# A change to a kernel

A Trainium2 kernel in raw Bass. Each change is traced through the code before it is run; then its result is given, and at the end why.

## The inputs

From the reference program:

~~~python
kernel_name = 'mk_adaln_attn_ffn_d2_seqx_r8_2ad019'
~~~

The reference program's inputs, by name, type and shape:

~~~text
x: float32 [4, 256, 256]
fside_BxSxS_0: float32 [4, 256, 256]
cond_512: float32 [4, 64]
L0_cond_w: float32 [256]
L0_cond_u: float32 [256]
L0_attn_Wq: float32 [256, 2048]
L0_attn_Wk: float32 [256, 2048]
L0_attn_Wv: float32 [256, 2048]
L0_attn_Ww: float32 [256, 2048]
L0_attn_cq: float32 [2048, 4]
L0_attn_ck: float32 [2048, 4]
L0_attn_cv: float32 [2048, 4]
L0_attn_Wf1: float32 [256, 128]
L0_attn_Wf2: float32 [128, 2048]
L0_attn_Wb: float32 [256, 16]
L0_attn_Wg1: float32 [256, 128]
L0_attn_Wg2: float32 [128, 2048]
L0_attn_bg2: float32 [2048]
L0_attn_norm_w: float32 [128]
L0_attn_Wo: float32 [2048, 256]
L0_cond2_w: float32 [256]
L0_cond2_u: float32 [256]
L0_ffn_gate_w: float32 [8, 256]
L0_ffn_w1: float32 [8, 512, 256]
L0_ffn_w2: float32 [8, 256, 512]
L0_ffn_w3: float32 [8, 512, 256]
L1_cond_w: float32 [256]
L1_cond_u: float32 [256]
L1_attn_wq: float32 [256, 256]
L1_attn_wk: float32 [256, 64]
L1_attn_wv: float32 [256, 64]
L1_attn_wo: float32 [256, 256]
L1_cond2_w: float32 [256]
L1_cond2_u: float32 [256]
L1_ffn_ln_w: float32 [256]
L1_ffn_ff_ln_w: float32 [256]
L1_ffn_wq: float32 [256, 2048]
L1_ffn_wk: float32 [256, 512]
L1_ffn_wv: float32 [256, 512]
L1_ffn_wo: float32 [2048, 256]
L1_ffn_gate_w: float32 [256, 8]
L1_ffn_w1: float32 [8, 256, 896]
L1_ffn_w3: float32 [8, 256, 896]
L1_ffn_w2: float32 [8, 896, 256]
~~~

## The kernel

This version passes the check below. Parts that the changes do not touch are left out, as marked.

~~~python
from contextlib import ExitStack
import numpy as np
import concourse.bass as bass
from concourse import mybir
F32 = mybir.dt.float32
F32R = mybir.dt.float32r
ALU = mybir.AluOpType
ACT = mybir.ActivationFunctionType
AX = mybir.AxisListType.X
P = 128
B, T, C, TD = 4, 256, 256, 64
N = B * T
CT = C // P
NT = N // P
HN = N // 2
NCOND = 4
GH, GK, LEVELS, KW = 16, 2, 8, 4
G_W = dict(q=0, k=256, v=512, w=768, f=1024, g=1152, o=1280, conv=1536, bg=1548)
G_COLS = 1552
BIG = 1e30
K_ID, K_MASK, K_CAUSAL = 0, 128, 128 + LEVELS * 128
K_COS1 = K_CAUSAL + 384
K_SIN1, K_COS2, K_SIN2 = K_COS1 + T, K_COS1 + 2 * T, K_COS1 + 3 * T
K_ROT1 = K_COS1 + 4 * T
K_ROT2 = K_ROT1 + P
K_RANK = K_ROT2 + P
K_COLS = K_RANK + 8
# ... lines 28 to 55 left out
def over_batches(ap, n=B):
    return ap.unsqueeze(1).broadcast_to([ap.shape[0], n, ap.shape[1]])
def build(nc, a):
    with ExitStack() as ctx:
        env = shared(nc, ctx)
# ... lines 61 to 71 left out
def shared(nc, ctx):
    keep = lambda name, cols: ctx.enter_context(nc.sbuf_tensor(name, [P, cols], F32))
    return dict(
        xT=keep("xT", CT * N),
        hT=keep("hT", CT * N),
        const=keep("const", K_COLS),
# ... lines 78 to 82 left out
        ps=ctx.enter_context(nc.psum_tensor("ps", [P, 8, 512], F32)),
# ... lines 84 to 86 left out
    xT, const, vec, hT, ones, eps, tf, dec = (env[k] for k in ("xT", "const", "vec", "hT", "ones", "eps", "tf", "dec"))
    with ExitStack() as ctx:
        s = Signals(nc, ctx, env, f"cond{i}")
        sb = lambda name, cols: ctx.enter_context(nc.sbuf_tensor(f"{name}_c{i}", [P, cols], F32))
# ... lines 91 to 102 left out
        by_batch = lambda ap: ap.rearrange("p (c b t) -> p c b t", c=CT, b=B)
        first = i == 0
# ... lines 105 to 219 left out
def slot_attention(nc, a, env):
    xT, const, vec, hT, ones, eps, ps = (env[k] for k in ("xT", "const", "vec", "hT", "ones", "eps", "ps"))
    SCALE = float(P) ** -0.5
    ident = const[:, K_ID:K_ID + P]
# ... lines 224 to 227 left out
    with ExitStack() as ctx:
        s = Signals(nc, ctx, env, "gsa")
        sb = lambda name, cols, dt=F32: ctx.enter_context(nc.sbuf_tensor(name, [P, cols], dt))
        wt = sb("wt", G_W["o"])
        wo = sb("wo", C)
# ... lines 233 to 253 left out
        stat = sb("stat", 3 * NT)
# ... lines 255 to 261 left out
        pair = lambda j: ps[:, 2 * j:2 * j + 2, :].rearrange("p a b -> p (a b)")
        by_batch = lambda ap: ap.rearrange("p (b t) -> p b t", b=B)
        packs = a["gsa"]
# ... lines 265 to 271 left out
        PROJ_PAIR = dict(w=3, k=3, q=3, v=1, f=3, g=1)
# ... lines 273 to 302 left out
        def _(pe):
            mm = nc.tensor.matmul
# ... lines 305 to 308 left out
            def project(f, j):
                name = PROJ[j]
                bank = 2 * PROJ_PAIR[name]
                if j == 0:
                    pe.wait_ge(s("proj_weights"), 16 * f + 16)
                else:
                    pe.wait_ge(s("proj_out"), NPROJ * f + min(j, {"v": 1, "f": 3, "g": 4}.get(name, j)))
                for half in range(2):
                    if name in "fg":
                        base = (name == "g") * N
                        last = mm(ps[:, bank + half, :], wt[:, G_W[name]:G_W[name] + P],
                                  low[:, base + half * HN:base + (half + 1) * HN], start=True, stop=True)
                    else:
                        for kt in range(CT):
                            last = mm(ps[:, bank + half, :], wt[:, G_W[name] + kt * P:G_W[name] + (kt + 1) * P],
                                      hT[:, kt * N + half * HN:kt * N + (half + 1) * HN], start=kt == 0, stop=kt == CT - 1)
                last.then_inc(s("proj"), 1)
# ... lines 326 to 332 left out
            def out(h, ct):
                if ct:
                    pe.wait_ge(s("x_added"), CT * h + ct)
                else:
                    pe.wait_ge(s("o_gated"), h + 1)
                    pe.wait_ge(s("out_weights"), 16 * h + 16)
                for half in range(2):
                    last = mm(ps[:, 6 + half, :], wo[:, ct * P:(ct + 1) * P], o[:, half * HN:(half + 1) * HN],
                              start=True, stop=True)
                last.then_inc(s("y_out"), 1)
# ... lines 343 to 359 left out
            def head(h, p, before, more):
# ... lines 361 to 375 left out
                def turn(l):
                    n = LEVELS * h + l
                    pe.wait_ge(s("writes"), n + 1)
                    if l >= 2:
                        pe.wait_ge(s("writes_t"), n - 1)
                    else:
                        pe.wait_ge(s("kq"), h + 1)
                    for i, tile in enumerate(range(NT) if l < LEVELS - 1 else range(0, NT, 2)):
                        c = l * N + tile * P
                        last = nc.tensor.transpose(ps[:, 2 * (l % 2) + i // 4, (i % 4) * P:(i % 4 + 1) * P], writes[:, c:c + P], ident)
                    last.then_inc(s("writes_t_ps"), 1)
# ... lines 387 to 459 left out
                def collect(l):
                    pe.wait_ge(s("aw_pairs"), LEVELS * h + l + 1)
                    c = (l % 2) * HN
                    if l < LEVELS - 1:
                        for i in range(NT):
                            dst = halves(ps[:, 6 + i // 4, (i % 4) * P:(i % 4 + 1) * P], l)[1]
# ... lines 466 to 489 left out
        def _(act):
# ... lines 491 to 497 left out
            def take(f, p, name):
                j = PROJ.index(name)
                src = pair(PROJ_PAIR[name])
# ... lines 501 to 629 left out
        def _(dve):
# ... lines 631 to 662 left out
            def add_out(h, ct):
                dve.wait_ge(s("y_out"), CT * h + ct + 1)
                x = xT[:, ct * N:(ct + 1) * N]
                v.tensor_tensor(x, x, pair(3), ALU.add).then_inc(s("x_added"), 1)
# ... lines 667 to 673 left out
            def head(h, p, before, more):
                def masked(l, products):
# ... lines 676 to 758 left out
def rmsnorm(nc, env, dst, col):
    vec, hT, ones, eps, ps = (env[k] for k in ("vec", "hT", "ones", "eps", "ps"))
    with ExitStack() as ctx:
# ... lines 762 to 766 left out
        def _(act):
            nc.scalar.activation(square[:, :], hT[:, :], ACT.Square).then_inc(s("square"), 1)
            act.wait_ge(s("sum"), 1)
            nc.scalar.activation(rnorm[:, :], ps[:, 0:2, :].rearrange("p a b -> p (a b)"), ACT.Ln, bias=eps[:, 1:2],
                                 scale=1.0 / C).then_inc(s("log"), 1)
# ... lines 772 to 789 left out
def moe(nc, a, env, layer):
    xT, const, vec, hT, ps = (env[k] for k in ("xT", "const", "vec", "hT", "ps"))
    packs = a[f"moe{layer}"]
    NE = 8
    NI = a[f"moe{layer}"].shape[0] // NE
# ... lines 795 to 799 left out
    with ExitStack() as ctx:
        sb = lambda name, cols: ctx.enter_context(nc.sbuf_tensor(f"{name}_moe{layer}", [P, cols], F32))
        acc = sb("acc", NT * C)
        if layer:
            rmsnorm(nc, env, acc, V_FFLN)
            src = acc
        else:
            src = hT
# ... lines 808 to 827 left out
        def _(sp):
            for slot in range(2):
                sp.dma_start(chunks[:, slot * CHUNK:(slot + 1) * CHUNK], packs[slot]).then_inc(s(f"chunk{slot}"), 16)
            with sp.Fori(0, NE * NI // 2 - 1) as i:
                for slot in range(2):
                    sp.wait_ge(s("split"), 2 * i + slot + 1)
                    nxt = packs[bass.ds(2 * i + slot + 2, 1)].rearrange("o p n -> p (o n)")
# ... lines 835 to 841 left out
        def _(pe):
            mm = nc.tensor.matmul
# ... lines 844 to 848 left out
            pe.sem_inc(s("y_ps"), 1)
# ... lines 850 to 880 left out
            ident = const[:, K_ID:K_ID + P]
# ... lines 882 to 895 left out
        def _(act):
            def split(e, slot, it):
                place = slot * NI + it
# ... lines 899 to 923 left out
        def _(pool):
            def split(e, slot, it):
                place = slot * NI + it
# ... lines 927 to 935 left out
        def _(dve):
# ... lines 937 to 943 left out
            each = lambda t: t[:, :].unsqueeze(2).broadcast_to([P, NT, NE])
# ... lines 945 to 960 left out
            def sparse_gate(scores, top, gate, n):
# ... lines 962 to 966 left out
                v.tensor_copy(st["index"][:, :], st[top][:, :]).then_inc(s("exp_in"), 1)
                dve.wait_ge(s("exp"), n)
# ... lines 969 to 972 left out
            if layer:
# ... lines 974 to 976 left out
                dve.wait_ge(s("exp"), 1)
# ... lines 978 to 990 left out
            with dve.Fori(0, NE // 2) as i:
                for slot in range(2):
                    e = 2 * i + slot
                    v.tensor_copy(mine[:, slot * NT:(slot + 1) * NT], comb[:, bass.ds(e * NT, NT)]).then_inc(s("mine"), 1)
                    for u in range(UNITS):
                        half, it = divmod(u, NI)
                        dve.wait_ge(s("silu"), UNITS * e + u + 1)
                        dve.wait_ge(s("up3_ps"), UNITS * e + u + 1)
                        c = slice(it * N + half * HN, it * N + (half + 1) * HN)
                        full = silu[:, (u % 2) * HN:(u % 2 + 1) * HN]
                        v.tensor_tensor(full, full, ps[:, 2 + u % 2, :], ALU.mult).then_inc(s("up_free"), 1)
                        if u == 0:
                            dve.wait_ge(s("y_ps"), NT * e + 1)
                        dve.wait_ge(s("up_free"), UNITS * e + u + 3)
                        v.tensor_copy(hid_high[:, c], full).then_inc(s("hid_high"), 1)
                        dve.wait_ge(s("hid_high"), UNITS * e + u + 1)
                        v.tensor_tensor(hid_low[:, c], full, hid_high[:, c], ALU.subtract).then_inc(s("hidden"), 1)
                    dve.wait_ge(s("mine"), e + 1)
                    for n in range(NT):
                        dve.wait_ge(s("y_ps"), NT * e + n + 2)
                        dve.wait_ge(s("y_free"), NT * e + n + 4)
                        tile = acc[:, n * C:(n + 1) * C]
                        c = slot * NT + n
                        v.scalar_tensor_tensor(tile, ps[:, 4 + n % 4, 0:C], mine[:, c:c + 1], tile, ALU.mult,
                                               ALU.add).then_inc(s("y_free"), 1)
            if layer:
                dve.wait_ge(s("y_ps"), NT * NE + 1)
                v.tensor_tensor(xT[:, :], xT[:, :], hT[:, :], ALU.add).then_inc(s("streams"), 1)
                dve.wait_ge(s("turned"), 1)
                dve.wait_ge(s("y_free"), NT * NE + 4)
                v.tensor_tensor(acc[:, :], acc[:, :], ps[:, 0:4, :].rearrange("p a b -> p (a b)"), ALU.add).then_inc(s("final"), 1)
                dve.wait_ge(s("final"), 1)
            else:
                dve.wait_ge(s("turned"), 1)
# ... lines 1025 to 1075 stand in the diff
    SCALE = float(HD) ** -0.5
    with ExitStack() as ctx:
        s = Signals(nc, ctx, env, "a1")
        sb = lambda name, cols: ctx.enter_context(nc.sbuf_tensor(name, [P, cols], F32))
        wkv = sb("wkv", 4 * P)
        wq = sb("wq", 4 * 2 * P)
        wo = sb("wo1", 4 * C)
        kT = sb("kT", N)
        qT = sb("qT", 4 * N)
        plain = sb("plain", 2 * N)
        spin = sb("spin", N)
        values = sb("values", N)
        probs = sb("probs", BUFS * 4 * SEG)
        probs_t = sb("probs_t", 2 * 4 * SEG)
        stat = sb("stat1", BUFS * 24)
        oT = sb("oT", 4 * N)
        block = ctx.enter_context(nc.Block())
        flat = lambda ap: ap.rearrange("p a b -> p (a b)")
        by_batch = lambda ap: ap.rearrange("p (b t) -> p b t", b=B)
        packs = a["att1"].rearrange("t p n -> p t n")
        ident = const[:, K_ID:K_ID + P]
        @block.sync
        def _(sp):
            sp.dma_start(wkv[:, :], a["att1_kv"]).then_inc(s("kv_weights"), 16)
            sp.dma_start(wq[:, :].rearrange("p (t n) -> p t n", t=4), packs[:, :, 0:2 * P]).then_inc(s("q_weights"), 16)
            sp.dma_start(wo[:, :].rearrange("p (t n) -> p t n", t=4), packs[:, :, 2 * P:2 * P + C]).then_inc(s("o_weights"), 16)
        @block.tensor
        def _(pe):
            mm = nc.tensor.matmul
            def project(r):
                if r == 0:
                    w = wkv[:, 0:2 * P]
                else:
                    w = wq[:, (r - 1) * 2 * P:r * 2 * P]
                    pe.wait_ge(s("q_weights"), 16)
                if r >= 2:
                    pe.wait_ge(s("plain"), r - 1)
                for half in range(2):
                    for kt in range(CT):
                        last = mm(ps[:, 4 * (r % 2) + half, :], w[:, kt * P:(kt + 1) * P],
                                  hT[:, kt * N + half * HN:kt * N + (half + 1) * HN], start=kt == 0, stop=kt == CT - 1)
                last.then_inc(s("plain_ps"), 1)
            def rotate(r):
                pe.wait_ge(s("plain"), r + 1)
                if r == 1:
                    pe.wait_ge(s("values"), 1)
                if r >= 2:
                    pe.wait_ge(s("roped"), r - 1)
                for half in range(2):
                    last = mm(ps[:, 4 * (r % 2) + 2 + half, :], const[:, K_ROT1:K_ROT1 + P],
                              plain[:, (r % 2) * N + half * HN:(r % 2) * N + (half + 1) * HN], start=True, stop=True)
                last.then_inc(s("rotated_ps"), 1)
# ... lines 1128 to 1133 left out
            last.then_inc(s("values_ps"), 1)
# ... lines 1135 to 1138 left out
            def scores(g):
                t, b = divmod(g, B)
                if g == 0:
                    pe.wait_ge(s("roped"), ROPES)
                else:
                    pe.wait_ge(s("masked"), g)
                for u in range(4):
                    rows = slice(32 * u, 32 * u + HD)
                    for q, (c, k) in enumerate(((0, P), (P, 2 * P))):
                        last = mm(ps[:, u, c:c + k], qT[rows, t * N + b * T + q * P:t * N + b * T + (q + 1) * P],
                                  kT[rows, b * T:b * T + k], start=True, stop=True)
                last.then_inc(s("scores_ps"), 1)
            def turn(g):
                pe.wait_ge(s("probs"), g + 1)
                if g:
                    pe.wait_ge(s("probs_t"), g)
                for piece in range(3):
                    for u in range(4):
                        c = (g % BUFS * 4 + u) * SEG + piece * P
                        last = nc.tensor.transpose(ps[:, 4 + piece, u * P:(u + 1) * P], probs[:, c:c + P], ident)
                last.then_inc(s("turned"), 1)
            def weigh(g):
                b = g % B
                pe.wait_ge(s("probs_t"), g + 1)
                if g:
                    pe.wait_ge(s("o"), g)
                for u in range(4):
                    rows = slice(32 * u, 32 * (u + 1))
                    for piece, (tile, q) in enumerate(((0, 0), (0, 1), (1, 1))):
                        c = (g % 2) * 4 * SEG + (piece * 4 + u) * P
                        last = mm(ps[rows, 7, q * P:(q + 1) * P], values[:, (2 * b + tile) * P + 32 * u:(2 * b + tile) * P + 32 * (u + 1)],
                                  probs_t[:, c:c + P], start=piece < 2, stop=piece != 1, skip_group_check=True)
                last.then_inc(s("o_ps"), 1)
            def out(first, stop):
                for ct in range(CT):
                    for half in range(2):
                        for t in range(first, stop):
                            last = mm(ps[:, 2 * ct + half, :], wo[:, t * C + ct * P:t * C + (ct + 1) * P],
                                      oT[:, t * N + half * HN:t * N + (half + 1) * HN], start=t == 0, stop=t == 3,
                                      skip_group_check=True)
                return last
# ... lines 1180 to 1195 left out
        def buffers(g):
            p = probs[:, g % BUFS * 4 * SEG:(g % BUFS + 1) * 4 * SEG].rearrange("p (u k) -> p u k", u=4)
            stats = [stat[:, (g % BUFS * 3 + i) * 8:(g % BUFS * 3 + i + 1) * 8] for i in range(3)]
            return p, (p[:, :, 0:P], p[:, :, P:SEG]), *stats
        @block.scalar
        def _(act):
            A = nc.scalar.activation
            def take_plain(r):
                act.wait_ge(s("plain_ps"), r + 1)
                if r >= 2:
                    act.wait_ge(s("roped"), r - 1)
                A(plain[:, (r % 2) * N:(r % 2 + 1) * N], flat(ps[:, 4 * (r % 2):4 * (r % 2) + 2, :]), ACT.Copy).then_inc(s("plain"), 1)
            take_plain(0)
            act.wait_ge(s("values_ps"), 1)
            A(values[:, :], flat(ps[:, 6:8, :]), ACT.Copy).then_inc(s("values"), 1)
            for r in range(1, ROPES):
                take_plain(r)
            for n in range(NG + 2):
                if n < NG:
                    p, parts, top, total, inverse = buffers(n)
                    act.wait_ge(s("minus_max"), n + 1)
                    for part in range(2):
                        for u in range(4):
                            c = 4 * part + u
                            last = A(parts[part][:, u, :], parts[part][:, u, :], ACT.Exp, bias=top[:, c:c + 1],
                                     accum_out=total[:, c:c + 1])
                    last.then_inc(s("exp"), 1)
                if 1 <= n <= NG:
                    g = n - 1
                    act.wait_ge(s("turned"), g + 1)
                    if g >= 2:
                        act.wait_ge(s("o_ps"), g - 1)
                    A(probs_t[:, (g % 2) * 4 * SEG:(g % 2 + 1) * 4 * SEG], flat(ps[:, 4:7, :]), ACT.Copy).then_inc(s("probs_t"), 1)
                if n >= 2:
                    g = n - 2
                    t, b = divmod(g, B)
                    act.wait_ge(s("o_ps"), g + 1)
                    A(oT[:, t * N + b * T:t * N + (b + 1) * T], ps[:, 7, 0:T], ACT.Copy).then_inc(s("o"), 1)
        @block.vector
        def _(dve):
            v = nc.vector
            cos, sin = (over_batches(const[:, k:k + T]) for k in (K_COS1, K_SIN1))
            for r in range(ROPES):
                dst = kT[:, :] if r == 0 else qT[:, (r - 1) * N:r * N]
                dve.wait_ge(s("plain"), r + 1)
                v.tensor_tensor(by_batch(dst), by_batch(plain[:, (r % 2) * N:(r % 2 + 1) * N]), cos, ALU.mult).then_inc(s("cos"), 1)
                dve.wait_ge(s("rotated_ps"), r + 1)
                if r:
                    dve.wait_ge(s("roped"), r)
                rotated = flat(ps[:, 4 * (r % 2) + 2:4 * (r % 2) + 4, :])
                v.tensor_tensor(by_batch(spin[:, :]), by_batch(rotated), sin, ALU.mult).then_inc(s("sin"), 1)
                dve.wait_ge(s("cos"), r + 1)
                dve.wait_ge(s("sin"), r + 1)
                v.tensor_tensor(dst, dst, spin[:, :], ALU.add).then_inc(s("roped"), 1)
            mask = const[:, K_CAUSAL:K_CAUSAL + SEG].unsqueeze(1).broadcast_to([P, 4, SEG])
            each = lambda ap, part: ap[:, 4 * part:4 * part + 4].unsqueeze(2).broadcast_to([P, 4, P * (part + 1)])
            for n in range(NG + 1):
                if n < NG:
                    p, parts, top, total, inverse = buffers(n)
                    dve.wait_ge(s("scores_ps"), n + 1)
                    if n >= BUFS:
                        dve.wait_ge(s("turned"), n - BUFS + 1)
                    v.scalar_tensor_tensor(p, ps[:, 0:4, 0:SEG], SCALE, mask, ALU.mult, ALU.add).then_inc(s("masked"), 1)
                    dve.wait_ge(s("masked"), n + 1)
                    v.tensor_reduce(top[:, 0:4], parts[0], AX, ALU.max)
                    v.tensor_reduce(top[:, 4:8], parts[1], AX, ALU.max).then_inc(s("max"), 1)
                    dve.wait_ge(s("max"), n + 1)
                    v.tensor_scalar(top, top, -1.0, None, ALU.mult).then_inc(s("minus_max"), 1)
                if n:
                    g = n - 1
                    p, parts, top, total, inverse = buffers(g)
                    dve.wait_ge(s("exp"), g + 1)
                    v.reciprocal(inverse, total).then_inc(s("inverse"), 1)
                    dve.wait_ge(s("inverse"), g + 1)
                    v.tensor_tensor(parts[0], parts[0], each(inverse, 0), ALU.mult)
                    v.tensor_tensor(parts[1], parts[1], each(inverse, 1), ALU.mult).then_inc(s("probs"), 1)
            dve.wait_ge(s("y_ps"), 1)
            v.tensor_tensor(xT[:, :], xT[:, :], flat(ps[:, 0:4, :]), ALU.add).then_inc(s("x_added"), 1)
# ... lines 1274 to 1428 stand in the diff
    i = np.arange(P)
    for l in range(LEVELS):
        k[:, K_MASK + l * P:K_MASK + (l + 1) * P] = ((i[:, None] >> (l + 1)) == (i[None] >> (l + 1))) & ((i[:, None] >> l) % 2 == 0) & ((i[None] >> l) % 2 == 1)
    k[:, K_RANK:K_RANK + 8] = np.arange(8, 0, -1)
    later = (i[None] > i[:, None]) * -BIG
    k[:, K_CAUSAL:K_CAUSAL + P] = later
    k[:, K_CAUSAL + 2 * P:K_CAUSAL + 3 * P] = later
    t = np.arange(T, dtype=np.float32)
    hd = 16
    f = (np.float32(1.0) / np.float32(10000.0) ** (np.arange(0, hd, 2, dtype=np.float32) / np.float32(hd))).astype(np.float32)
    ang = np.tile((t[:, None] * f[None]).astype(np.float32), (1, 2)).T
    for g in range(4):
        k[32 * g:32 * g + hd, K_COS1:K_COS1 + T] = np.cos(ang)
        k[32 * g:32 * g + hd, K_SIN1:K_SIN1 + T] = np.sin(ang)
        for d in range(hd):
            src, sign = (d + 8, -1) if d < 8 else (d - 8, 1)
            k[32 * g + src, K_ROT1 + 32 * g + d] = sign
    f = (np.float32(1000000.0) ** (-np.arange(0, P, 2, dtype=np.float32) / np.float32(P))).astype(np.float32)
    ang = np.repeat((t[:, None] * f[None]).astype(np.float32), 2, axis=1).T
    k[:, K_COS2:K_COS2 + T] = np.cos(ang)
    k[:, K_SIN2:K_SIN2 + T] = np.sin(ang)
    for d in range(0, P, 2):
        k[d + 1, K_ROT2 + d] = -1
        k[d, K_ROT2 + d + 1] = 1
    return k
def rows(w):
    return w.reshape(-1, P, w.shape[-1]).transpose(1, 0, 2)
def flat_rows(w):
    return rows(w).reshape(P, -1)
def layout(inp):
    g = lambda name: np.asarray(inp[name])
    out = {}
    out["xT"] = flat_rows(g("x").reshape(N, C).T)
# ... lines 1462 to 1467 stand in the diff
        vec[:, V_U + 2 * i:V_U + 2 * i + 2] = g(name + "_u").reshape(CT, P).T
    vec[:, V_NORM] = g("L0_attn_norm_w")
    vec[:, V_LN:V_LN + 2] = g("L1_ffn_ln_w").reshape(CT, P).T
    vec[:, V_FFLN:V_FFLN + 2] = g("L1_ffn_ff_ln_w").reshape(CT, P).T
    vec[:, V_GATE0:V_GATE0 + 16] = flat_rows(g("L0_ffn_gate_w").T)
    vec[:, V_GATE1:V_GATE1 + 16] = flat_rows(g("L1_ffn_gate_w"))
    out["vec"] = vec
    out["low_w"] = np.concatenate([flat_rows(g("L0_attn_" + name)) for name in ("Wf1", "Wg1", "Wb")], axis=1)
    gsa = np.zeros((GH, P, G_COLS), np.float32)
    for h in range(GH):
        c = slice(h * P, (h + 1) * P)
        for key, name in (("q", "Wq"), ("k", "Wk"), ("v", "Wv"), ("w", "Ww")):
            gsa[h, :, G_W[key]:G_W[key] + 2 * P] = flat_rows(g("L0_attn_" + name)[:, c])
        gsa[h, :, G_W["f"]:G_W["f"] + P] = g("L0_attn_Wf2")[:, c]
        gsa[h, :, G_W["g"]:G_W["g"] + P] = g("L0_attn_Wg2")[:, c]
        gsa[h, :, G_W["o"]:G_W["o"] + C] = g("L0_attn_Wo")[c]
        for j, name in enumerate(("cq", "ck", "cv")):
            gsa[h, :, G_W["conv"] + 4 * j:G_W["conv"] + 4 * j + 4] = g("L0_attn_" + name)[c]
# ... lines 1486 to 1489 left out
def layout_rest(g, out):
    kv = np.zeros((P, 4 * P), np.float32)
    for kt in range(CT):
        for h in range(4):
            c = kt * P + 32 * h
            kv[:, c:c + 16] = g("L1_attn_wk")[kt * P:(kt + 1) * P, 16 * h:16 * h + 16]
            kv[:, 2 * P + c:2 * P + c + 16] = g("L1_attn_wv")[kt * P:(kt + 1) * P, 16 * h:16 * h + 16]
    out["att1_kv"] = kv
# ... lines 1498 to 1506 left out
    for kv in range(4):
        c = slice(kv * P, (kv + 1) * P)
        heads = [slice(h * P, (h + 1) * P) for h in range(4 * kv, 4 * kv + 4)]
# ... lines 1510 to 1529 left out
~~~

## The check

Each version is built for the chip and then run in the instruction-level simulator with its race detector on. The run must end, and the outputs must be finite and agree with the reference within bounds. A version can fail by a data race, a semaphore race, a deadlock, NaN or inf, wrong values, a read of memory that it has not written, or a refusal by the build. The simulator fills memory that was never written with NaN and refuses most reads of bytes that still belong to an earlier tile. The race detector takes semaphore waits and drains, with what follows from them, as order. Queue order serves between TensorE's matmuls and transposes, except in the row-tile case below; on another engine it does not order a compute instruction's write after an earlier compute instruction's read, whatever the distance. It also counts as data races, when nothing orders them, two engines on one PSUM bank and 32-partition quadrant, reads included; two matmuls from different row tiles of one tiling mode into one bank and quadrant; and two Pool instructions in which different Q7 cores both read or both write the same 16 partitions, the cores being counted from each operand's start partition. A wait on an engine's compute instruction covers its earlier compute instructions. Most reads of SBUF or PSUM bytes last written under another tensor's name are refused, padding included.

## Change 1, to the kernel above

~~~diff
--- before.py
+++ after.py
@@ -1025,51 +1025,6 @@
                 v.tensor_tensor(xT[:, :], xT[:, :], ps[:, 0:4, :].rearrange("p a b -> p (a b)"), ALU.add).then_inc(s("final"), 1)
                 dve.wait_ge(s("final"), 1)
 SEG = 3 * P
-def softmax_groups(nc, dve, s, first_group, count, env, probs, stat, scale):
-    const, ps = env["const"], env["ps"]
-    v = nc.vector
-    mask = const[:, K_CAUSAL:K_CAUSAL + SEG].unsqueeze(1).broadcast_to([P, 4, SEG])
-    each = lambda ap, part: ap[:, 4 * part:4 * part + 4].unsqueeze(2).broadcast_to([P, 4, P * (part + 1)])
-    for n in range(count + 1):
-        if n < count:
-            g = first_group + n
-            p, parts, top, total, inverse = softmax_buffers(probs, stat, n % 2)
-            dve.wait_ge(s("scores_ps"), g + 1)
-            v.scalar_tensor_tensor(p, ps[:, 0:4, 0:SEG], scale, mask, ALU.mult, ALU.add).then_inc(s("masked"), 1)
-            dve.wait_ge(s("masked"), g + 2)
-            v.tensor_reduce(top[:, 0:4], parts[0], AX, ALU.max)
-            v.tensor_reduce(top[:, 4:8], parts[1], AX, ALU.max).then_inc(s("max"), 1)
-            dve.wait_ge(s("max"), g + 1)
-            v.tensor_scalar(top, top, -1.0, None, ALU.mult).then_inc(s("minus_max"), 1)
-        if n:
-            g = first_group + n - 1
-            p, parts, top, total, inverse = softmax_buffers(probs, stat, (n - 1) % 2)
-            dve.wait_ge(s("exp"), g + 1)
-            v.reciprocal(inverse, total).then_inc(s("inverse"), 1)
-            dve.wait_ge(s("inverse"), g + 1)
-            v.tensor_tensor(parts[0], parts[0], each(inverse, 0), ALU.mult)
-            v.tensor_tensor(parts[1], parts[1], each(inverse, 1), ALU.mult).then_inc(s("probs"), 1)
-def softmax_buffers(probs, stat, buf):
-    p = probs[:, buf * 4 * SEG:(buf + 1) * 4 * SEG].rearrange("p (u k) -> p u k", u=4)
-    stats = [stat[:, (buf * 3 + i) * 8:(buf * 3 + i + 1) * 8] for i in range(3)]
-    return p, (p[:, :, 0:P], p[:, :, P:SEG]), *stats
-def softmax_exp(nc, act, s, g, buf, probs, stat):
-    p, parts, top, total, inverse = softmax_buffers(probs, stat, buf)
-    act.wait_ge(s("minus_max"), g + 1)
-    for part in range(2):
-        for u in range(4):
-            c = 4 * part + u
-            last = nc.scalar.activation(parts[part][:, u, :], parts[part][:, u, :], ACT.Exp, bias=top[:, c:c + 1],
-                                        accum_out=total[:, c:c + 1])
-    last.then_inc(s("exp"), 1)
-def turn_probs(nc, pe, s, g, buf, env, probs):
-    ps, ident = env["ps"], env["const"][:, K_ID:K_ID + P]
-    pe.wait_ge(s("probs"), g + 1)
-    for piece in range(3):
-        for u in range(4):
-            c = (buf * 4 + u) * SEG + piece * P
-            last = nc.tensor.transpose(ps[:, 4 + piece, u * P:(u + 1) * P], probs[:, c:c + P], ident)
-    last.then_inc(s("turned"), 1)
 def attention1(nc, a, env):
     xT, const, hT, ps = (env[k] for k in ("xT", "const", "hT", "ps"))
     HD, NG, ROPES, BUFS = 16, 4 * B, 5, 3
@@ -1274,155 +1229,308 @@
             dve.wait_ge(s("x_added"), 1)
 def attention2(nc, a, env):
     const, hT, ps = (env[k] for k in ("const", "hT", "ps"))
-    KV, REP = 4, 4
+    KV, REP, STEPS, ROPES, BUFS = 4, 4, 32, 5, 3
+    SCALE = float(P) ** -0.5
+    HSEG = 6 * P
+    WP = (2 + REP) * C
     with ExitStack() as ctx:
         sb = lambda name, cols: ctx.enter_context(nc.sbuf_tensor(name, [P, cols], F32))
         nT = sb("nT", CT * N)
         rmsnorm(nc, env, nT, V_LN)
         s = Signals(nc, ctx, env, "a2")
-        wp = sb("wp", (2 + REP) * C)
-        wo = sb("wo2", REP * C)
-        kT = sb("kT2", N)
-        qT = sb("qT2", REP * N)
-        plain = sb("plain2", 2 * N)
-        spin = sb("spin2", N)
-        values = sb("values2", N)
-        probs = sb("probs2", 2 * 4 * SEG)
-        probs_t = sb("probs_t2", 4 * SEG)
-        stat = sb("stat2", 48)
-        oT = sb("oT2", REP * N)
+        causal = sb("causal", HSEG)
+        wp = sb("wp", 2 * WP)
+        wo = sb("wo2", 2 * REP * C)
+        kT = sb("kT2", 2 * N)
+        qT = sb("qT2", 2 * REP * N)
+        values = sb("values2", 2 * N)
+        oT = sb("oT2", 2 * REP * N)
+        plain = sb("plain2", 4 * HN)
+        spin = sb("spin2", 2 * HN)
+        probs = sb("probs2", BUFS * HSEG)
+        probs_t = sb("probs_t2", 2 * HSEG)
+        stat = sb("stat2", BUFS * 12)
         block = ctx.enter_context(nc.Block())
         flat = lambda ap: ap.rearrange("p a b -> p (a b)")
-        by_batch = lambda ap: ap.rearrange("p (b t) -> p b t", b=B)
+        by_batch = lambda ap: ap.rearrange("p (b t) -> p b t", b=B // 2)
+        ident = const[:, K_ID:K_ID + P]
         packs = a["att2"]
-        WP = (2 + REP) * C
-        ROPES = 1 + REP
+        ropes = {-2: (0, 2)}
+        outs, values_at = {}, {}
+        for kv in range(KV):
+            ropes[8 * kv] = (kv, 3)
+            ropes[8 * kv + 2] = (kv, 4)
+            if kv:
+                outs.update({8 * kv + 1: (kv - 1, (0,)), 8 * kv + 3: (kv - 1, (1, 2)), 8 * kv + (6 if kv + 1 < KV else 4): (kv - 1, (3,))})
+            if kv + 1 < KV:
+                ropes.update({8 * kv + 4: (kv + 1, 0), 8 * kv + 5: (kv + 1, 1), 8 * kv + 7: (kv + 1, 2)})
+                values_at[8 * kv + 6] = kv + 1
+        unit = lambda kv, r, half: 2 * (ROPES * kv + r) + half
+        place = lambda kv, r, half: (kT[:, (kv % 2) * N + half * HN:(kv % 2) * N + (half + 1) * HN] if r == 0 else
+                                     qT[:, ((kv % 2) * REP + r - 1) * N + half * HN:((kv % 2) * REP + r - 1) * N + (half + 1) * HN])
+        scores_ps, turned_ps, o_bank = ps[:, 0:2, :], ps[:, 2:4, :], 4
         @block.sync
         def _(sp):
-            sp.dma_start(wp[:, :], packs[0, :, 0:WP]).then_inc(s("p_weights"), 16)
-            sp.dma_start(wo[:, :], packs[0, :, WP:WP + REP * C]).then_inc(s("o_weights"), 16)
-            with sp.Fori(0, KV - 1) as kv:
-                nxt = packs[bass.ds(kv + 1, 1)].rearrange("o p n -> p (o n)")
-                sp.wait_ge(s("plain_ps"), ROPES * kv + ROPES)
-                sp.dma_start(wp[:, :], nxt[:, 0:WP]).then_inc(s("p_weights"), 16)
-                sp.wait_ge(s("y_ps"), 2 * kv + 2)
-                sp.dma_start(wo[:, :], nxt[:, WP:WP + REP * C]).then_inc(s("o_weights"), 16)
+            for kv in range(KV):
+                if kv >= 2:
+                    sp.wait_ge(s("plain_ps"), unit(kv - 2, ROPES - 1, 1) + 1)
+                    sp.wait_ge(s("values_ps"), 2 * (kv - 1))
+                sp.dma_start(wp[:, (kv % 2) * WP:(kv % 2 + 1) * WP], packs[kv, :, 0:WP]).then_inc(s(f"p_weights{kv % 2}"), 16)
+                if kv == 0:
+                    sp.dma_start(causal[:, :], a["causal"]).then_inc(s("causal"), 16)
+                if kv >= 2:
+                    sp.wait_ge(s("y_ps"), 4 * (kv - 1))
+                sp.dma_start(wo[:, (kv % 2) * REP * C:(kv % 2 + 1) * REP * C], packs[kv, :, WP:WP + REP * C]).then_inc(s(f"o_weights{kv % 2}"), 16)
         @block.tensor
         def _(pe):
             mm = nc.tensor.matmul
-            with pe.Fori(0, KV) as kv:
-                def project(r):
-                    w = wp[:, (0 if r == 0 else (1 + r) * C):]
-                    if r >= 2:
-                        pe.wait_ge(s("plain"), ROPES * kv + r - 1)
-                    for half in range(2):
+            uses = []
+            def bank(released_by, value):
+                n = len(uses)
+                if n >= 3:
+                    name, count = uses[n - 3]
+                    pe.wait_ge(s(name), count)
+                uses.append((released_by, value))
+                return ps[:, 5 + n % 3, :]
+            def project(kv, r):
+                w = wp[:, (kv % 2) * WP + (0 if r == 0 else (1 + r) * C):]
+                pe.wait_ge(s(f"p_weights{kv % 2}"), 16 * (kv // 2) + 16)
+                for half in range(2):
+                    dst = bank("plain", unit(kv, r, half) + 1)
+                    for kt in range(CT):
+                        last = mm(dst, w[:, kt * P:(kt + 1) * P], nT[:, kt * N + half * HN:kt * N + (half + 1) * HN],
+                                  start=kt == 0, stop=kt == CT - 1)
+                    last.then_inc(s("plain_ps"), 1)
+            def rotate(kv, r):
+                for half in range(2):
+                    n = unit(kv, r, half)
+                    pe.wait_ge(s("plain"), n + 1)
+                    dst = bank("sin", n + 1)
+                    mm(dst, const[:, K_ROT2:K_ROT2 + P], plain[:, (n % 4) * HN:(n % 4 + 1) * HN],
+                       start=True, stop=True).then_inc(s("rotated_ps"), 1)
+            def project_values(kv):
+                pe.wait_ge(s(f"p_weights{kv % 2}"), 16 * (kv // 2) + 16)
+                for half in range(2):
+                    dst = bank("values", 2 * kv + half + 1)
+                    for i in range(4):
+                        n = 4 * half + i
                         for kt in range(CT):
-                            last = mm(ps[:, 4 * (r % 2) + half, :], w[:, kt * P:(kt + 1) * P],
-                                      nT[:, kt * N + half * HN:kt * N + (half + 1) * HN], start=kt == 0, stop=kt == CT - 1)
-                    last.then_inc(s("plain_ps"), 1)
-                pe.wait_ge(s("p_weights"), 16 * kv + 16)
-                pe.wait_ge(s("masked"), REP * kv + 1)
-                project(0)
-                pe.wait_ge(s("h_added"), 2 * kv + 1)
-                for n in range(NT):
-                    for kt in range(CT):
-                        last = mm(ps[:, 6 + n // 4, (n % 4) * P:(n % 4 + 1) * P], nT[:, kt * N + n * P:kt * N + (n + 1) * P],
-                                  wp[:, C + kt * P:C + (kt + 1) * P], start=kt == 0, stop=kt == CT - 1)
-                last.then_inc(s("values_ps"), 1)
-                for r in range(ROPES):
-                    if r + 1 < ROPES:
-                        project(r + 1)
-                    if r == 1:
-                        pe.wait_ge(s("values"), kv + 1)
-                    pe.wait_ge(s("plain"), ROPES * kv + r + 1)
-                    if r >= 2:
-                        pe.wait_ge(s("roped"), ROPES * kv + r)
-                    for half in range(2):
-                        last = mm(ps[:, 4 * (r % 2) + 2 + half, :], const[:, K_ROT2:K_ROT2 + P],
-                                  plain[:, (r % 2) * N + half * HN:(r % 2) * N + (half + 1) * HN], start=True, stop=True)
-                    last.then_inc(s("rotated_ps"), 1)
-                def scores(j):
-                    pe.wait_ge(s("masked"), REP * kv + j + 1)
-                    if j == 0:
-                        pe.wait_ge(s("roped"), ROPES * kv + ROPES + 1)
-                    for u in range(B):
-                        for q, (c, k) in enumerate(((0, P), (P, 2 * P))):
-                            last = mm(ps[:, u, c:c + k], qT[:, j * N + u * T + q * P:j * N + u * T + (q + 1) * P],
-                                      kT[:, u * T:u * T + k], start=True, stop=True)
-                    last.then_inc(s("scores_ps"), 1)
-                def weigh(j):
-                    g = REP * kv + j
-                    pe.wait_ge(s("probs_t"), g + 1)
-                    for u in range(B):
-                        for piece, (tile, q) in enumerate(((0, 0), (0, 1), (1, 1))):
-                            c = (piece * 4 + u) * P
-                            col = (u % 2) * T + q * P
-                            last = mm(ps[:, 4 + u // 2, col:col + P], values[:, (2 * u + tile) * P:(2 * u + tile + 1) * P],
-                                      probs_t[:, c:c + P], start=piece < 2, stop=piece != 1, skip_group_check=True)
-                    last.then_inc(s("o_ps"), 1)
-                scores(0)
-                scores(1)
-                for j in range(REP):
-                    g = REP * kv + j
-                    pe.wait_ge(s("o"), g + 1)
-                    turn_probs(nc, pe, s, g, j % 2, env, probs)
-                    if j + 2 < REP:
-                        scores(j + 2)
-                    weigh(j)
-                pe.wait_ge(s("o"), REP * kv + REP + 1)
-                pe.wait_ge(s("o_weights"), 16 * kv + 16)
-                for ct in range(CT):
-                    for half in range(2):
-                        for j in range(REP):
-                            last = mm(ps[:, 6 - 2 * ct + half, :], wo[:, j * C + ct * P:j * C + (ct + 1) * P],
-                                      oT[:, j * N + half * HN:j * N + (half + 1) * HN], start=j == 0, stop=j == REP - 1)
-                    last.then_inc(s("y_ps"), 1)
+                            last = mm(dst[:, i * P:(i + 1) * P], nT[:, kt * N + n * P:kt * N + (n + 1) * P],
+                                      wp[:, (kv % 2) * WP + C + kt * P:(kv % 2) * WP + C + (kt + 1) * P], start=kt == 0, stop=kt == CT - 1)
+                    last.then_inc(s("values_ps"), 1)
+            def out_part(dst, kv, i, heads):
+                ct, half = divmod(i, 2)
+                for j in heads:
+                    last = mm(dst, wo[:, ((kv % 2) * REP + j) * C + ct * P:((kv % 2) * REP + j) * C + (ct + 1) * P],
+                              oT[:, ((kv % 2) * REP + j) * N + half * HN:((kv % 2) * REP + j) * N + (half + 1) * HN],
+                              start=j == 0, stop=j == REP - 1, skip_group_check=True)
+                return last
+            def out(kv, i):
+                pe.wait_ge(s(f"o_weights{kv % 2}"), 16 * (kv // 2) + 16)
+                pe.wait_ge(s("o"), 8 * (kv + 1))
+                out_part(bank("h_added", 4 * kv + i + 1), kv, i, range(REP)).then_inc(s("y_ps"), 1)
+            def scores(n):
+                kv, j, pair = n // 8, n % 8 // 2, n % 2
+                pe.wait_ge(s("roped"), unit(kv, j + 1, 1) + 1)
+                if n:
+                    pe.wait_ge(s("masked"), n)
+                for i in range(2):
+                    q = qT[:, ((kv % 2) * REP + j) * N + (2 * pair + i) * T:((kv % 2) * REP + j) * N + (2 * pair + i + 1) * T]
+                    k = kT[:, (kv % 2) * N + (2 * pair + i) * T:(kv % 2) * N + (2 * pair + i + 1) * T]
+                    mm(ps[:, 0, i * T:(i + 1) * T], q[:, P:T], k, start=True, stop=True)
+                    last = mm(ps[:, 1, i * P:(i + 1) * P], q[:, 0:P], k[:, 0:P], start=True, stop=True)
+                last.then_inc(s("scores_ps"), 1)
+            def turn(n):
+                pe.wait_ge(s("probs"), n + 1)
+                if n:
+                    pe.wait_ge(s("probs_t"), n)
+                for i in range(6):
+                    c = (n % BUFS) * HSEG + i * P
+                    last = nc.tensor.transpose(ps[:, 2 + i // 4, (i % 4) * P:(i % 4 + 1) * P], probs[:, c:c + P], ident)
+                last.then_inc(s("turned"), 1)
+            def weigh(n):
+                kv, pair = n // 8, n % 2
+                pe.wait_ge(s("probs_t"), n + 1)
+                pe.wait_ge(s("values"), 2 * kv + 2)
+                if n:
+                    pe.wait_ge(s("o"), n)
+                p = probs_t[:, (n % 2) * HSEG:(n % 2 + 1) * HSEG]
+                for i in range(2):
+                    v0, v1 = (values[:, (kv % 2) * N + (2 * (2 * pair + i) + tile) * P:(kv % 2) * N + (2 * (2 * pair + i) + tile + 1) * P]
+                              for tile in range(2))
+                    mm(ps[:, o_bank, i * T:i * T + P], v0, p[:, (4 + i) * P:(5 + i) * P], start=True, stop=True)
+                    mm(ps[:, o_bank, i * T + P:(i + 1) * T], v0, p[:, 2 * i * P:(2 * i + 1) * P], start=True, stop=False)
+                    last = mm(ps[:, o_bank, i * T + P:(i + 1) * T], v1, p[:, (2 * i + 1) * P:(2 * i + 2) * P], start=False, stop=True)
+                last.then_inc(s("o_ps"), 1)
+            project(0, 0)
+            project(0, 1)
+            rotate(0, 0)
+            project_values(0)
+            rotate(0, 1)
+            for n in range(-2, STEPS):
+                if n + 2 < STEPS:
+                    scores(n + 2)
+                if n in ropes:
+                    project(*ropes[n])
+                if n in values_at:
+                    project_values(values_at[n])
+                if n == STEPS - 1:
+                    pe.wait_ge(s("masked"), STEPS)
+                    pe.wait_ge(s(f"o_weights{(KV - 1) % 2}"), 16 * (KV // 2))
+                    pe.wait_ge(s("o"), STEPS - 2)
+                    for name, count in uses[-3:]:
+                        pe.wait_ge(s(name), count)
+                    for i in range(4):
+                        out_part(ps[:, (0, 1, 5, 6)[i], :], KV - 1, i, range(REP - 1))
+                if n >= 0:
+                    turn(n)
+                if n in ropes:
+                    rotate(*ropes[n])
+                if n in outs:
+                    for i in outs[n][1]:
+                        out(outs[n][0], i)
+                if n >= 1:
+                    weigh(n - 1)
+            weigh(STEPS - 1)
+            pe.wait_ge(s("o"), STEPS)
+            for i in range(4):
+                out_part(ps[:, (0, 1, 5, 6)[i], :], KV - 1, i, (REP - 1,)).then_inc(s("y_ps"), 1)
+        def buffers(n):
+            p = probs[:, (n % BUFS) * HSEG:(n % BUFS + 1) * HSEG]
+            parts = (p[:, 0:2 * T].rearrange("p (u k) -> p u k", u=2), p[:, 2 * T:HSEG].rearrange("p (u k) -> p u k", u=2))
+            stats = [stat[:, ((n % BUFS) * 3 + i) * 4:((n % BUFS) * 3 + i + 1) * 4] for i in range(3)]
+            return p, parts, *stats
         @block.scalar
         def _(act):
             A = nc.scalar.activation
-            act.sem_inc(s("o"), 1)
-            with act.Fori(0, KV) as kv:
-                act.wait_ge(s("values_ps"), kv + 1)
-                A(values[:, :], flat(ps[:, 6:8, :]), ACT.Copy).then_inc(s("values"), 1)
-                for r in range(ROPES):
-                    n = ROPES * kv + r
+            fills = [0]
+            def take_plain(kv, r, banks):
+                for half, b in enumerate(banks):
+                    n = unit(kv, r, half)
                     act.wait_ge(s("plain_ps"), n + 1)
-                    act.wait_ge(s("roped"), ROPES * kv + max(r - 1, 0) + 1)
-                    A(plain[:, (r % 2) * N:(r % 2 + 1) * N], flat(ps[:, 4 * (r % 2):4 * (r % 2) + 2, :]), ACT.Copy).then_inc(s("plain"), 1)
-                for j in range(REP + 1):
-                    if j < REP:
-                        softmax_exp(nc, act, s, REP * kv + j, j % 2, probs, stat)
-                    if j:
-                        g = REP * kv + j - 1
-                        act.wait_ge(s("turned"), g + 1)
-                        A(probs_t[:, :], flat(ps[:, 4:7, :]), ACT.Copy).then_inc(s("probs_t"), 1)
-                        act.wait_ge(s("o_ps"), g + 1)
-                        A(oT[:, (j - 1) * N:j * N], flat(ps[:, 4:6, :]), ACT.Copy).then_inc(s("o"), 1)
+                    if n >= 4:
+                        act.wait_ge(s("rotated_ps"), n - 3)
+                        act.wait_ge(s("cos"), n - 3)
+                    A(plain[:, (n % 4) * HN:(n % 4 + 1) * HN], ps[:, b, :], ACT.Copy).then_inc(s("plain"), 1)
+            def take_values(kv, banks):
+                for half, b in enumerate(banks):
+                    act.wait_ge(s("values_ps"), 2 * kv + half + 1)
+                    if kv >= 2:
+                        act.wait_ge(s("o_ps"), 8 * (kv - 1))
+                    A(values[:, (kv % 2) * N + half * HN:(kv % 2) * N + (half + 1) * HN], ps[:, b, :], ACT.Copy).then_inc(s("values"), 1)
+            def next_banks(count):
+                first = fills[0]
+                fills[0] += count
+                return [5 + (first + i) % 3 for i in range(count)]
+            take_plain(0, 0, next_banks(2))
+            take_plain(0, 1, next_banks(2))
+            next_banks(2)
+            take_values(0, next_banks(2))
+            next_banks(2)
+            for n in range(-2, STEPS + 1):
+                if n in ropes:
+                    take_plain(*ropes[n], next_banks(2))
+                if n in values_at:
+                    take_values(values_at[n], next_banks(2))
+                if 0 <= n + 1 < STEPS:
+                    p, parts, top, total, inverse = buffers(n + 1)
+                    act.wait_ge(s("minus_max"), n + 2)
+                    for part in range(2):
+                        for u in range(2):
+                            c = 2 * part + u
+                            last = A(parts[part][:, u, :], parts[part][:, u, :], ACT.Exp, bias=top[:, c:c + 1], accum_out=total[:, c:c + 1])
+                    last.then_inc(s("exp"), 1)
+                if n in ropes:
+                    next_banks(2)
+                if n in outs:
+                    next_banks(len(outs[n][1]))
+                if 0 <= n < STEPS:
+                    act.wait_ge(s("turned"), n + 1)
+                    if n >= 2:
+                        act.wait_ge(s("o_ps"), n - 1)
+                    A(probs_t[:, (n % 2) * HSEG:(n % 2 + 1) * HSEG], flat(turned_ps)[:, 0:HSEG], ACT.Copy).then_inc(s("probs_t"), 1)
+                if n >= 1:
+                    kv, j, pair = (n - 1) // 8, (n - 1) % 8 // 2, (n - 1) % 2
+                    act.wait_ge(s("o_ps"), n)
+                    if kv >= 2:
+                        act.wait_ge(s("y_ps"), 4 * (kv - 1))
+                    A(oT[:, ((kv % 2) * REP + j) * N + pair * HN:((kv % 2) * REP + j) * N + (pair + 1) * HN], ps[:, o_bank, :],
+                      ACT.Copy).then_inc(s("o"), 1)
         @block.vector
         def _(dve):
             v = nc.vector
-            cos, sin = (over_batches(const[:, k:k + T]) for k in (K_COS2, K_SIN2))
-            for free in ("masked", "roped", "h_added"):
-                dve.sem_inc(s(free), 1)
-            with dve.Fori(0, KV) as kv:
-                for r in range(ROPES):
-                    n = ROPES * kv + r
-                    dst = kT[:, :] if r == 0 else qT[:, (r - 1) * N:r * N]
+            cos, sin = (over_batches(const[:, k:k + T], B // 2) for k in (K_COS2, K_SIN2))
+            fills = [0]
+            def next_banks(count):
+                first = fills[0]
+                fills[0] += count
+                return [5 + (first + i) % 3 for i in range(count)]
+            def rope(kv, r, banks):
+                for half in range(2):
+                    n = unit(kv, r, half)
                     dve.wait_ge(s("plain"), n + 1)
-                    v.tensor_tensor(by_batch(dst), by_batch(plain[:, (r % 2) * N:(r % 2 + 1) * N]), cos, ALU.mult).then_inc(s("cos"), 1)
+                    if kv >= 2:
+                        dve.wait_ge(s("scores_ps"), 8 * (kv - 1))
+                    v.tensor_tensor(by_batch(place(kv, r, half)), by_batch(plain[:, (n % 4) * HN:(n % 4 + 1) * HN]), cos,
+                                    ALU.mult).then_inc(s("cos"), 1)
+                for half, b in enumerate(banks):
+                    n = unit(kv, r, half)
                     dve.wait_ge(s("rotated_ps"), n + 1)
-                    dve.wait_ge(s("roped"), n + 1)
-                    rotated = flat(ps[:, 4 * (r % 2) + 2:4 * (r % 2) + 4, :])
-                    v.tensor_tensor(by_batch(spin[:, :]), by_batch(rotated), sin, ALU.mult).then_inc(s("sin"), 1)
+                    if n >= 2:
+                        dve.wait_ge(s("roped"), n - 1)
+                    v.tensor_tensor(by_batch(spin[:, half * HN:(half + 1) * HN]), by_batch(ps[:, b, :]), sin, ALU.mult).then_inc(s("sin"), 1)
+                for half in range(2):
+                    n = unit(kv, r, half)
                     dve.wait_ge(s("cos"), n + 1)
                     dve.wait_ge(s("sin"), n + 1)
-                    v.tensor_tensor(dst, dst, spin[:, :], ALU.add).then_inc(s("roped"), 1)
-                softmax_groups(nc, dve, s, REP * kv, REP, env, probs, stat, float(P) ** -0.5)
-                for ct in range(CT):
-                    dve.wait_ge(s("y_ps"), 2 * kv + ct + 1)
-                    c = slice(ct * N, (ct + 1) * N)
-                    v.tensor_tensor(hT[:, c], hT[:, c], flat(ps[:, 6 - 2 * ct:8 - 2 * ct, :]), ALU.add).then_inc(s("h_added"), 1)
-                dve.wait_ge(s("h_added"), 2 * kv + 3)
+                    dst = place(kv, r, half)
+                    v.tensor_tensor(dst, dst, spin[:, half * HN:(half + 1) * HN], ALU.add).then_inc(s("roped"), 1)
+            def add_out(kv, i, src):
+                ct, half = divmod(i, 2)
+                dve.wait_ge(s("y_ps"), 4 * kv + i + 1)
+                if kv:
+                    dve.wait_ge(s("h_added"), 4 * (kv - 1) + i + 1)
+                c = slice(ct * N + half * HN, ct * N + (half + 1) * HN)
+                v.tensor_tensor(hT[:, c], hT[:, c], src, ALU.add).then_inc(s("h_added"), 1)
+            dve.wait_ge(s("causal"), 16)
+            next_banks(4)
+            rope(0, 0, next_banks(2))
+            next_banks(2)
+            rope(0, 1, next_banks(2))
+            each = lambda ap, part, k: ap[:, 2 * part:2 * part + 2].unsqueeze(2).broadcast_to([P, 2, k])
+            for n in range(-2, STEPS):
+                if n + 2 < STEPS:
+                    m = n + 2
+                    p, parts, top, total, inverse = buffers(m)
+                    dve.wait_ge(s("scores_ps"), m + 1)
+                    if m >= BUFS:
+                        dve.wait_ge(s("turned"), m - BUFS + 1)
+                    v.scalar_tensor_tensor(p, flat(scores_ps)[:, 0:HSEG], SCALE, causal[:, :], ALU.mult, ALU.add).then_inc(s("masked"), 1)
+                    dve.wait_ge(s("masked"), m + 1)
+                    v.tensor_reduce(top[:, 0:2], parts[0], AX, ALU.max)
+                    v.tensor_reduce(top[:, 2:4], parts[1], AX, ALU.max).then_inc(s("max"), 1)
+                    dve.wait_ge(s("max"), m + 1)
+                    v.tensor_scalar(top, top, -1.0, None, ALU.mult).then_inc(s("minus_max"), 1)
+                if n in ropes:
+                    next_banks(2)
+                if n in values_at:
+                    next_banks(2)
+                if n in ropes:
+                    rope(*ropes[n], next_banks(2))
+                if n in outs:
+                    for i, b in zip(outs[n][1], next_banks(len(outs[n][1]))):
+                        add_out(outs[n][0], i, ps[:, b, :])
+                if 0 <= n + 1 < STEPS:
+                    m = n + 1
+                    p, parts, top, total, inverse = buffers(m)
+                    dve.wait_ge(s("exp"), m + 1)
+                    v.reciprocal(inverse, total).then_inc(s("inverse"), 1)
+                    dve.wait_ge(s("inverse"), m + 1)
+                    v.tensor_tensor(parts[0], parts[0], each(inverse, 0, T), ALU.mult)
+                    v.tensor_tensor(parts[1], parts[1], each(inverse, 1, P), ALU.mult).then_inc(s("probs"), 1)
+            for i in range(4):
+                add_out(KV - 1, i, ps[:, (0, 1, 5, 6)[i], :])
+            dve.wait_ge(s("h_added"), 4 * KV)
 def constants():
     k = np.zeros((P, K_COLS), np.float32)
     k[:, K_ID:K_ID + P] = np.eye(P)
@@ -1462,6 +1570,8 @@
     out["fT"] = flat_rows(g("fside_BxSxS_0").reshape(N, C).T)
     out["emb"] = g("cond_512").reshape(-1)
     out["const"] = constants()
+    later, none = (np.arange(P)[None] > np.arange(P)[:, None]) * np.float32(-BIG), np.zeros((P, P), np.float32)
+    out["causal"] = np.concatenate([none, later, none, later, later, later], axis=1).astype(np.float32)
     vec = np.zeros((P, V_COLS), np.float32)
     for i, name in enumerate(("L0_cond", "L0_cond2", "L1_cond", "L1_cond2")):
         vec[:, V_W + 2 * i:V_W + 2 * i + 2] = g(name + "_w").reshape(CT, P).T
~~~

### Trace

1. Hunks in order.
   - The four shared softmax helpers go.
   - `attention2` is rewritten and fully unrolled: 32 steps of two batches each. `kT`, `qT`, `values`, `oT`, `wp` and `wo` have two slots, `plain` has four half slots, `spin` two halves, `probs` three slots, `probs_t` two. PSUM: scores in banks 0-1, transposes in 2-3, output in 4, a rotation over 5-7.
   - `layout` gains `out["causal"]`.

2. Removed helpers. Printed `attention1` defines its own `buffers` and its own softmax loop, and calls none of the four names. The old `sem_inc` seeds on `o`, `masked`, `roped` and `h_added` go with the loops that counted from 1. The new waits (`masked >= n` under `if n`, `o >= n`) count from 0. The lines that register inputs are left out, so how `a["causal"]` is declared is not visible.

3. Space, in KiB per partition: nT 8, causal 3, wp 12, wo 8, kT 8, qT 32, values 8, oT 32, plain 8, spin 4, probs 9, probs_t 6, stat about 0.1, which makes about 138. With xT 8, hT 8 and const 11 the sum is near 165, well below 208 even with the small tensors left out.

4. Do the three bank counters agree?
   - PE prologue: project(0,0) is uses 0,1 (banks 5,6), project(0,1) is 2,3 (7,5), rotate(0,0) is 4,5 (6,7), values 6,7 (5,6), rotate(0,1) 8,9 (7,5).
   - ACT calls 2, 2, skip 2, values 2, skip 2, giving 5,6 / 7,5 / 5,6.
   - DVE skips 4, ropes on 4,5, skips 2, ropes on 8,9.
   - In the loop all three take project, values, rotate, outs in that order. At n=-2 project(0,2) is uses 10,11, banks 6,7, on PE and ACT alike. The counters agree.

5. Is a bank free when reused? `bank` waits on use n-3. Use 3 (bank 5) waits plain>=1; use 7 (bank 6) waits sin>=1; use 8 (bank 7) waits sin>=2; use 9 (bank 5) waits values>=1. The counts are per half, as the increments are. Units rise along `ropes`: (0,2),(0,3),(0,4),(1,0),(1,1),(1,2)..., so `unit+1` is the true value of plain, sin and roped.

6. Could the prologue deadlock? project_values half 1 needs sin 1. DVE needs causal 16, plain 1 and 2, rotated 1, all of them issued earlier. scores(0) needs roped 4, from rope(0,1), which needs rotated 4; rotate(0,1) precedes scores(0) on PE. ACT's unit 4 waits rotated>=1 and cos>=1. No cycle.

7. Middle trip, n=8.
   - PE: scores(10) needs roped unit(1,2,1)+1=16, roped at step 7, and masked 10, from DVE step 7. project(1,3) follows. turn(8) needs probs 9 (DVE step 7) and probs_t 8 (ACT step 7). rotate needs the plain that ACT takes first in step 8. weigh(7) needs probs_t 8 and o 7 (ACT step 7).
   - ACT: exp(9) needs minus_max 10 (DVE step 7), then turned 9, then o_ps 8.
   - DVE: mask(10) needs scores_ps 11, then rotated, then exp 10, which ACT issues ahead of its turned wait. Everything points back or to an earlier place in the same step.
   - scores(8) at n=6 needs roped 14, from n=5. scores(12) at n=10 needs (1,3), from n=8.

8. Outs. out(0,0) at n=9 waits o>=8, produced in ACT step 8 after weigh(7) in PE step 8. At n=10 rotate's first half waits h_added 1, from DVE step 9. At n=14 values take two banks and the out waits on sin of step 13. `outs` keys (9,11,14,17,19,22,25,27,28) never meet a `ropes` key, so no out waits on a rope of its own step. y_ps order per kv is 1..4.

9. Slot reuse.
   - plain unit n: `rotated_ps >= n-3` and `cos >= n-3` cover both readers of unit n-4.
   - spin: `roped >= n-1` covers the add of unit n-2.
   - kT/qT for kv=2 wait scores_ps>=8; kv=3 waits 16.
   - values for kv=2 wait o_ps>=8.
   - oT for kv=2 waits y_ps>=4, complete at PE step 14, first needed in ACT step 17.
   - probs(m) waits turned>=m-2, so turn(m-3) is done.
   - probs_t slot waits o_ps>=n-1, so weigh(n-2) is done.

10. Does DVE overwrite `inverse` or `top` behind its own reads, which queue order would not cover? mask(m) waits turned>=m-2; turn(m-3) itself waited probs m-2, which covers those reads and exp(m-3). ACT writes `total` after minus_max(m), which covers reciprocal(m-3). Ordered.

11. DMA. wp slot 0 for kv=2 waits plain_ps>=10 and values_ps>=2, the last readers of kv=0; kv=3 waits 20 and 4. wo waits y_ps>=4 and 8. Each slot has its own semaphore, and the second load follows PE's wait on the first, so no partial counts mix, as the Trainium skill's DMA bandwidth page requires. SP holds wp for kv=3 behind y_ps 4 (step 14), while project(3,0) comes at n=20: no cycle.

12. Scores layout. Bank 0 gets [b0 q1, 256][b1 q1, 256], bank 1 gets [b0 q0][b1 q0]. The mask is [none, later, none, later, later, later]: the same order. Turned chunks 0..3 are (b0 k0, b0 k1, b1 k0, b1 k1) for q1 and 4,5 for q0. weigh pairs v0 with 4+i and with 2i, and v1 with 2i+1, which is correct. Only 768 columns are read and all 768 are written.

13. Accumulation in bank 4. Could a `start=True` clear an open group? The q1 group is start, then at once start=False; the next start comes after it closes. By the Trainium skill's PSUM page only the bits are cleared, so finished data stays. project_values closes each slice before the next as well.

14. Tail, n=31. Early `out_part` on banks 0,1,5,6 waits masked 32, o_weights1 32, o 30 (heads 0-2 are items 24..29), and h_added 10, 11, 12 for all three rotating banks. masked 32 comes from DVE step 29, o 30 from ACT step 30. The groups stay open while turn and weigh touch only banks 2-4, so their bits survive until head 3 adds with start=False after o>=32. y_ps goes 13..16 and DVE's final adds wait exactly that, with h_added 9+i for hT.

15. Shapes and engines. `by_batch` halves are [P,2,256] and cos/sin are broadcast with n=2. The flat PSUM reads are by DVE and ACT only. Every DVE op has at most one PSUM tensor input, and all operands start at partition 0. Reduce outputs [P,2] match `top[:, 0:2]` and `top[:, 2:4]`.

16. Weighing. No fault has appeared. The riskiest access is the early output group in banks 0,1,5,6 at n=31; `pe.wait_ge(s("masked"), STEPS)` and the loop over `uses[-3:]` close it. The remainder is the unseen input registration. The forecast is a pass.

Verdict before the run: it passes the check (chance of passing: 88 in 100).

### Result

The version passed the check.

## Why change 1 passed

A near version failed with a semaphore race:

~~~text
SemaphoreRace: PE (I-6660) waits for semaphore $175 a2_p_weights >= 16, which can be met by SP (I-6642) (incremented it to 16) and also by SP (I-6645) (incremented it to 32): on hardware the wait may pass after either.
~~~

From that version to this one:

~~~diff
--- before.py
+++ after.py
@@ -1276,10 +1276,10 @@
                     sp.wait_ge(s("plain_ps"), unit(kv - 2, ROPES - 1, 1) + 1)
                     sp.wait_ge(s("values_ps"), 2 * (kv - 1))
-                sp.dma_start(wp[:, (kv % 2) * WP:(kv % 2 + 1) * WP], packs[kv, :, 0:WP]).then_inc(s("p_weights"), 16)
+                sp.dma_start(wp[:, (kv % 2) * WP:(kv % 2 + 1) * WP], packs[kv, :, 0:WP]).then_inc(s(f"p_weights{kv % 2}"), 16)
                 if kv == 0:
                     sp.dma_start(causal[:, :], a["causal"]).then_inc(s("causal"), 16)
                 if kv >= 2:
                     sp.wait_ge(s("y_ps"), 4 * (kv - 1))
-                sp.dma_start(wo[:, (kv % 2) * REP * C:(kv % 2 + 1) * REP * C], packs[kv, :, WP:WP + REP * C]).then_inc(s("o_weights"), 16)
+                sp.dma_start(wo[:, (kv % 2) * REP * C:(kv % 2 + 1) * REP * C], packs[kv, :, WP:WP + REP * C]).then_inc(s(f"o_weights{kv % 2}"), 16)
         @block.tensor
         def _(pe):
@@ -1295,5 +1295,5 @@
             def project(kv, r):
                 w = wp[:, (kv % 2) * WP + (0 if r == 0 else (1 + r) * C):]
-                pe.wait_ge(s("p_weights"), 16 * kv + 16)
+                pe.wait_ge(s(f"p_weights{kv % 2}"), 16 * (kv // 2) + 16)
                 for half in range(2):
                     dst = bank("plain", unit(kv, r, half) + 1)
@@ -1310,5 +1310,5 @@
                        start=True, stop=True).then_inc(s("rotated_ps"), 1)
             def project_values(kv):
-                pe.wait_ge(s("p_weights"), 16 * kv + 16)
+                pe.wait_ge(s(f"p_weights{kv % 2}"), 16 * (kv // 2) + 16)
                 for half in range(2):
                     dst = bank("values", 2 * kv + half + 1)
@@ -1327,5 +1327,5 @@
                 return last
             def out(kv, i):
-                pe.wait_ge(s("o_weights"), 16 * kv + 16)
+                pe.wait_ge(s(f"o_weights{kv % 2}"), 16 * (kv // 2) + 16)
                 pe.wait_ge(s("o"), 8 * (kv + 1))
                 out_part(bank("h_added", 4 * kv + i + 1), kv, i, range(REP)).then_inc(s("y_ps"), 1)
@@ -1377,5 +1377,5 @@
                 if n == STEPS - 1:
                     pe.wait_ge(s("masked"), STEPS)
-                    pe.wait_ge(s("o_weights"), 16 * KV)
+                    pe.wait_ge(s(f"o_weights{(KV - 1) % 2}"), 16 * (KV // 2))
                     pe.wait_ge(s("o"), STEPS - 2)
                     for name, count in uses[-3:]:
~~~

The place most easily broken is the double-buffered weight load. SP issues `wp` for kv=0 and kv=1 with no wait between them, so both DMAs can be in flight. In the near version both increment `p_weights`, and PE's first wait is `16 * kv + 16` = 16. The message says that wait can be met by SP I-6642 (to 16) or I-6645 (to 32). These are likely the kv=0 and kv=1 `wp` loads.

The deciding rule comes from the message, and the DMA page of the Trainium skill agrees: a DMA's 16 increments come from engines that finish independently, so each in-flight slot needs its own semaphore where a wait is meant for one load alone.

Here `s(f"p_weights{kv % 2}")` gives each slot its own count. The second load of slot 0 stands behind `unit(kv - 2, ROPES - 1, 1) + 1` = 10 on `plain_ps`, and PE reaches 10 only after its wait for 16. Slot 1 is held in the same way by 20. `o_weights` is split alike. Its reloads wait for `y_ps` 4 and 8, which follow PE's waits on those slots. A fault on `o_weights` in the near version is likely but not run, since the message names only `a2_p_weights`.

On a chip. No chip run of this version is shown, and a pass in the simulator leaves that open.

The trace in hindsight. The forecast was right. Step 11 decided it: one semaphore per slot, with the second load behind PE's wait on the first. Its thresholds recount to 10 and 2, 20 and 4, and 4 and 8. The bank rotation in steps 4 and 5, the weigh and mask order in step 12, and the tail counts in step 14 (30, 32, `h_added` 10 to 12, `y_ps` 13 to 16) also recount. Steps 2 and 16 left open how `a["causal"]` is registered, in lines left out; the pass settles that, and the space left open by the small tensors in step 3.

To carry over. When a weight load becomes double-buffered, check that loads which can be in flight together do not share a semaphore on which a wait counts only some of them, and that each reload of a slot is ordered after the consumer's reads of that slot, and after its wait on the slot's previous load or after the increments which that wait counted.
